# First hand-synchronised version of a pre-norm block: causal linear attention with 16 heads, then a top-2-of-8 expert FFN using split fp16 matmuls

A Trainium2 kernel in raw Bass, reviewed for correctness before it was run.

## The reference

~~~python
import numpy as np
import jax
import jax.numpy as jnp
def _softmax(x, axis=-1):
    return jax.nn.softmax(x, axis=axis)
def _gelu(x):
    return jax.nn.gelu(x, approximate=True)
def _silu(x):
    return jax.nn.silu(x)
def _sigmoid(x):
    return jax.nn.sigmoid(x)
def _layernorm(x, axis=-1, eps=1e-05):
    m = jnp.mean(x, axis=axis, keepdims=True)
    v = jnp.var(x, axis=axis, keepdims=True)
    return (x - m) / jnp.sqrt(v + eps)
def _scatter_add(tgt, idx, src, axis=0):
    return tgt.at[idx].add(src)
def _segment_sum(src, seg, n):
    return jax.ops.segment_sum(src, seg, n)
kernel_name = 'mk_seq_preln_d1_jaxref_r8_93ebb0'
def setup_inputs(seed: int=0):
    np.random.seed(seed)
    _w = jnp.asarray
    def _L0_attn_setup():
        import jax, jax.numpy as jnp
        import numpy as np
        from jax import lax
        N_EMBD = 128
        N_HEAD = 16
        HEAD_DIM = N_EMBD // N_HEAD
        EPS = 1e-06
        B, T = (4, 256)
        def _feature_map(x):
            return jax.nn.elu(x) + 1.0
        key = jax.random.key(seed)
        ks = jax.random.split(key, 5)
        scale = 1.0 / np.sqrt(N_EMBD)
        return {'x': jax.random.normal(ks[0], (B, T, N_EMBD), jnp.float32), 'W_attn': jax.random.normal(ks[1], (N_EMBD, 3 * N_EMBD), jnp.float32) * scale, 'b_attn': jax.random.normal(ks[2], (3 * N_EMBD,), jnp.float32) * 0.01, 'W_proj': jax.random.normal(ks[3], (N_EMBD, N_EMBD), jnp.float32) * scale, 'b_proj': jax.random.normal(ks[4], (N_EMBD,), jnp.float32) * 0.01}
    _L0_attn_in = _L0_attn_setup()
    def _L0_ffn_setup():
        import jax, jax.numpy as jnp
        import numpy as np
        B, S, D = (4, 256, 128)
        EXP = 4
        H = EXP * D
        E = 8
        TOP_K = 2
        key = jax.random.key(seed)
        ks = jax.random.split(key, 8)
        scale1 = 1.0 / np.sqrt(D)
        scale2 = 1.0 / np.sqrt(H)
        x = jax.random.normal(ks[0], (B, S, D), dtype=jnp.float32)
        W1 = jax.random.uniform(ks[1], (E, D, H), jnp.float32, -scale1, scale1)
        b1 = jax.random.uniform(ks[2], (E, H), jnp.float32, -scale1, scale1)
        W2 = jax.random.uniform(ks[3], (E, H, D), jnp.float32, -scale2, scale2)
        b2 = jax.random.uniform(ks[4], (E, D), jnp.float32, -scale2, scale2)
        Wr = jax.random.uniform(ks[5], (D, E), jnp.float32, -scale1, scale1)
        br = jax.random.uniform(ks[6], (E,), jnp.float32, -scale1, scale1)
        return {'input_emb': x, 'W1': W1, 'b1': b1, 'W2': W2, 'b2': b2, 'Wr': Wr, 'br': br}
    _L0_ffn_in = _L0_ffn_setup()
    _d = {'L0_attn_x': _L0_attn_in['x'], 'L0_attn_W_attn': _L0_attn_in['W_attn'], 'L0_attn_b_attn': _L0_attn_in['b_attn'], 'L0_attn_W_proj': _L0_attn_in['W_proj'], 'L0_attn_b_proj': _L0_attn_in['b_proj'], 'L0_ffn_W1': _L0_ffn_in['W1'], 'L0_ffn_b1': _L0_ffn_in['b1'], 'L0_ffn_W2': _L0_ffn_in['W2'], 'L0_ffn_b2': _L0_ffn_in['b2'], 'L0_ffn_Wr': _L0_ffn_in['Wr'], 'L0_ffn_br': _L0_ffn_in['br']}
    _x0 = _d['L0_attn_x']
    _d['L0_attn_x'] = jax.random.normal(jax.random.fold_in(jax.random.key(seed), 1), (16, 256, 128), dtype=_x0.dtype)
    del _x0
    return _d
def reference(L0_attn_x, L0_attn_W_attn, L0_attn_b_attn, L0_attn_W_proj, L0_attn_b_proj, L0_ffn_W1, L0_ffn_b1, L0_ffn_W2, L0_ffn_b2, L0_ffn_Wr, L0_ffn_br):
    def _L0_attn_ref(x, W_attn, b_attn, W_proj, b_proj):
        import jax, jax.numpy as jnp
        import numpy as np
        from jax import lax
        N_EMBD = 128
        N_HEAD = 16
        HEAD_DIM = N_EMBD // N_HEAD
        EPS = 1e-06
        B, T = (4, 256)
        def _feature_map(x):
            return jax.nn.elu(x) + 1.0
        Bb, Tt, C = x.shape
        qkv = x @ W_attn + b_attn
        q, k, v = jnp.split(qkv, 3, axis=-1)
        def to_heads(t):
            return t.reshape(Bb, Tt, N_HEAD, HEAD_DIM).transpose(1, 0, 2, 3)
        q = _feature_map(to_heads(q))
        k = _feature_map(to_heads(k))
        v = to_heads(v)
        def step(carry, inp):
            kv, ksum = carry
            qt, kt, vt = inp
            kv = kv + kt[..., :, None] * vt[..., None, :]
            ksum = ksum + kt
            num = jnp.einsum('bhi,bhij->bhj', qt, kv)
            den = jnp.einsum('bhi,bhi->bh', qt, ksum)[..., None] + EPS
            return ((kv, ksum), num / den)
        init = (jnp.zeros((Bb, N_HEAD, HEAD_DIM, HEAD_DIM), x.dtype), jnp.zeros((Bb, N_HEAD, HEAD_DIM), x.dtype))
        _, y = lax.scan(step, init, (q, k, v))
        y = y.transpose(1, 0, 2, 3).reshape(Bb, Tt, C)
        return y @ W_proj + b_proj
    def _L0_ffn_ref(input_emb, W1, b1, W2, b2, Wr, br):
        import jax, jax.numpy as jnp
        import numpy as np
        B, S, D = (4, 256, 128)
        EXP = 4
        H = EXP * D
        E = 8
        TOP_K = 2
        logits = jnp.einsum('bsd,de->bse', input_emb, Wr) + br
        route_w = jax.nn.softmax(logits, axis=-1)
        _, topk_idx = jax.lax.top_k(route_w, TOP_K)
        mask = jax.nn.one_hot(topk_idx, E, dtype=route_w.dtype).sum(-2)
        routed = route_w * mask
        routed = routed / routed.sum(axis=-1, keepdims=True)
        h = jax.nn.relu(jnp.einsum('bsd,edh->ebsh', input_emb, W1) + b1[:, None, None, :])
        expert_out = jnp.einsum('ebsh,ehd->ebsd', h, W2) + b2[:, None, None, :]
        return jnp.einsum('bse,ebsd->bsd', routed, expert_out)
    x = L0_attn_x
    x = x + _L0_attn_ref(_layernorm(x, axis=-1), L0_attn_W_attn, L0_attn_b_attn, L0_attn_W_proj, L0_attn_b_proj)
    x = x + _L0_ffn_ref(_layernorm(x, axis=-1), L0_ffn_W1, L0_ffn_b1, L0_ffn_W2, L0_ffn_b2, L0_ffn_Wr, L0_ffn_br)
    return x
_drawn_inputs = setup_inputs
def setup_inputs(seed=0):
    import zlib
    import numpy as np
    out = dict(_drawn_inputs(seed))
    spreads = {}
    factors = {'L0_attn_b_attn': 3.594, 'L0_attn_b_proj': 3.761, 'L0_ffn_b1': 3.826, 'L0_ffn_b2': 3.225}
    for name, (base, spread) in spreads.items():
        noise = np.random.default_rng([zlib.crc32(name.encode()), seed]).standard_normal(out[name].shape)
        drawn = base * np.exp(spread * noise) if base else spread * noise
        out[name] = jnp.asarray(drawn.astype(out[name].dtype))
    for name, factor in factors.items():
        out[name] = (out[name] * factor).astype(out[name].dtype)
    return out
~~~

## The kernel

A first version; none has passed the check yet.

The kernel keeps the residual stream in SBUF and runs LayerNorm, QKV, elu+1 features, a triangular-matmul prefix sum of k⊗v, projection, a second LayerNorm, a router and eight dense experts. All five engines are ordered by explicit semaphores, and the DVE pre-credits some of these so that double buffers start out free. Expert matmuls use fp16 high and low parts with power-of-two scales computed on chip. Large early buffers (`qk`, `vaug`, `nd`, `kv_s`) are reused as FFN storage.

~~~python
from contextlib import ExitStack
import concourse.bass as bass
from concourse import mybir
F32 = mybir.dt.float32
F16 = mybir.dt.float16
BF16 = mybir.dt.bfloat16
I32 = mybir.dt.int32
ALU = mybir.AluOpType
ACT = mybir.ActivationFunctionType
AX = mybir.AxisListType
def block_kernel(nc, x_d, wqkv_d, bqkv_d, wproj_d, bproj_d, w1_d, b1_d, w2_d, b2_d, wr_d, br_d, out_d):
    P = 128
    SEQS, T, D = x_d.shape
    NT = SEQS * T // P
    U = SEQS
    TPU = T // P
    H, DH = 16, D // 16
    E, _, HID = w1_d.shape
    HC = HID // P
    DV = DH + 1
    KV = DV * DH
    LN_EPS, DEN_EPS = 1e-5, 1e-6
    LOADS = 4
    TPL = NT // LOADS
    assert TPU == 2 and D == P and U % 2 == 0
    HEADS = [(0, 6), (6, 11), (11, 16)]
    X_SCALE = 2.0 ** 11
    W_TOP = 2.0 ** 9
    H_TOP = 2.0 ** 14
    TOK = 512
    NB = NT * P // TOK
    SUB = TOK // P
    xv = x_d.rearrange("s (a p) d -> p (s a) d", p=P)
    ov = out_d.rearrange("s (a p) d -> p (s a) d", p=P)
    with ExitStack() as ctx:
        def sb(name, shape, dt=F32):
            return ctx.enter_context(nc.sbuf_tensor(name, shape, dt))
        def sem(name):
            return ctx.enter_context(nc.semaphore(name))
        ps = ctx.enter_context(nc.psum_tensor("ps", [P, 8, 512], F32))
        x = sb("x", [P, NT, D])
        wqkv = sb("wqkv", [P, 3 * D])
        bqkv = sb("bqkv", [P, 3 * D])
        wproj = sb("wproj", [P, D])
        bproj = sb("bproj", [P, D])
        wr = sb("wr", [P, E])
        br = sb("br", [P, E])
        w1h = sb("w1h", [P, E, HID], F16)
        w1l = sb("w1l", [P, E, HID], F16)
        w2h = sb("w2h", [P, E, HC, D], F16)
        w2l = sb("w2l", [P, E, HC, D], F16)
        wf = sb("wf", [P, 2, E * HID])
        b1r = sb("b1r", [E * HC, P])
        b1T = sb("b1T", [P, E * HC])
        b1s = sb("b1s", [P, E * HC])
        b2p = sb("b2p", [3, E, D], BF16)
        ones3 = sb("ones3", [3, P], BF16)
        ident = sb("ident", [P, P])
        tri = sb("tri", [P, P])
        ones = sb("ones", [P, P])
        neghalf = sb("neghalf", [P, NT])
        iota_i = sb("iota_i", [P, E], I32)
        iota = sb("iota", [P, E])
        st = sb("st", [P, NT, 6])
        lnt = sb("lnt", [P, 7, NT])
        rstd = sb("rstd", [P, 2, NT])
        xn_s = sb("xn_s", [P, 2, TPU, D])
        xT_s = sb("xT_s", [P, 2, T])
        work = sb("work", [P, 2 * H * KV])
        qk = sb("qk", [P, NT, 2 * D])
        vaug = sb("vaug", [P, NT, H, DV])
        kv_s = sb("kv_s", [P, 2, TPU, H, KV])
        nd = sb("nd", [P, NT, H * DV])
        rd = sb("rd", [P, NT, H])
        lg = sb("lg", [P, NT, E])
        r8 = sb("r8", [P, 5, NT, E])
        r1 = sb("r1", [P, 8, NT])
        routed = sb("routed", [P, NT, E])
        b2hml = sb("b2hml", [1, 3, E * D], BF16)
        sc = sb("sc", [P, 24])
        ndf = nd[:, :, :].rearrange("p t n -> p (t n)")
        xTh = ndf[:, 0:NT * P // 2].bitcast(F16)
        xTl = ndf[:, NT * P // 2:NT * P].bitcast(F16)
        kvf = kv_s[:, :, :, :, :].rearrange("p b a h n -> p (b a h n)")
        b2r, b2s, b2f = (kvf[0:1, n * E * D:(n + 1) * E * D] for n in range(3))
        te = work[:, 0:4 * T * 2].rearrange("p (w a t d) -> p w a t d", w=2, a=2, t=TPU)
        t_s, e_s = te[:, 0], te[:, 1]
        m_s = work[:, :].rearrange("p (a n) -> p a n", a=2)
        h32 = qk[:, 0:16, :].rearrange("p (b c n) d -> p b c (n d)", b=2, c=HC)
        hh = vaug[:, 0:15, :, :].rearrange("p t h d -> p (t h d)")[:, 0:2048].bitcast(F16).rearrange(
            "p (b c n) -> p b c n", b=2, c=HC)
        hl = vaug[:, 15:31, :, :].rearrange("p t h d -> p (t h d)")[:, 0:2048].bitcast(F16).rearrange(
            "p (b c n) -> p b c n", b=2, c=HC)
        x_in = [sem(f"x_in{g}") for g in range(LOADS)]
        wq_in = sem("wq_in")
        w1_in = sem("w1_in")
        w2_in = sem("w2_in")
        small_in = [sem(f"small_in{g}") for g in range(7)]
        const_done = sem("const_done")
        chain = sem("chain")
        pchain = sem("pchain")
        achain = sem("achain")
        stats_done = sem("stats_done")
        rstd_done = sem("rstd_done")
        bn_done = sem("bn_done")
        norm_done = sem("norm_done")
        xT_done = sem("xT_done")
        xT_out = sem("xT_out")
        qkv_done = sem("qkv_done")
        qkv_free = sem("qkv_free")
        t_done = sem("t_done")
        relu_done = sem("relu_done")
        exp_done = sem("exp_done")
        phi_done = sem("phi_done")
        kv_done = sem("kv_done")
        pfx_done = sem("pfx_done")
        m_done = sem("m_done")
        red_done = sem("red_done")
        xb_done = sem("xb_done")
        y_done = sem("y_done")
        yT_done = sem("yT_done")
        yT_out = sem("yT_out")
        proj_done = sem("proj_done")
        x2_done = sem("x2_done")
        var2_done = sem("var2_done")
        norm2_done = sem("norm2_done")
        x2T_done = sem("x2T_done")
        x2T_out = sem("x2T_out")
        xh_done = sem("xh_done")
        xl_done = sem("xl_done")
        lg_done = sem("lg_done")
        lgs_done = sem("lgs_done")
        gap_done = sem("gap_done")
        gexp_done = sem("gexp_done")
        routed_done = sem("routed_done")
        b1T_done = sem("b1T_done")
        b1T_out = sem("b1T_out")
        wabs_done = sem("wabs_done")
        wmax_done = sem("wmax_done")
        wall_done = sem("wall_done")
        scale_done = sem("scale_done")
        whi_done = sem("whi_done")
        wlo_done = sem("wlo_done")
        b2_done = sem("b2_done")
        b2_in = sem("b2_in")
        up_done = sem("up_done")
        relu1_done = sem("relu1_done")
        hi_done = sem("hi_done")
        lo_done = sem("lo_done")
        down_done = sem("down_done")
        acc_done = sem("acc_done")
        out_done = sem("out_done")
        block = ctx.enter_context(nc.Block())
        def units(eng, body, first, end):
            with eng.Fori(first // 2, end // 2) as it:
                for par in range(2):
                    body(it * 2 + par, par)
        def tiles(t, u):
            return t[:, bass.ds(u * TPU, TPU)]
        @block.sync
        def _(sp):
            for g in range(LOADS):
                sp.dma_start(x[:, g * TPL:(g + 1) * TPL, :], xv[:, g * TPL:(g + 1) * TPL, :]).then_inc(x_in[g], 16)
            sp.dma_start(wf[:, 0, :].rearrange("p (e h) -> p e h", e=E), w1_d.rearrange("e d h -> d e h")).then_inc(w1_in, 16)
            sp.dma_start(wf[:, 1, :].rearrange("p (e c d) -> p e c d", e=E, c=HC),
                         w2_d.rearrange("e (c p) d -> p e c d", p=P)).then_inc(w2_in, 16)
            sp.wait_ge(pfx_done, NT + 2)
            sp.dma_start(b2r, b2_d.rearrange("e d -> (e d)").unsqueeze(0)).then_inc(small_in[6], 16)
            sp.wait_ge(b2_done, 1)
            for r in range(3):
                sp.dma_start(b2p[r:r + 1, :, :].rearrange("p e d -> p (e d)"), b2hml[0:1, r, :]).then_inc(b2_in, 16)
            for b in range(NB):
                sp.wait_ge(acc_done, (b + 1) * E * SUB + 2 * SUB)
                sp.dma_start(ov[:, b * SUB:(b + 1) * SUB, :], x[:, b * SUB:(b + 1) * SUB, :]).then_inc(out_done, 16)
            sp.wait_ge(out_done, 16 * NB)
        @block.gpsimd
        def _(pool):
            nc.gpsimd.memset(ident[:], 0.0).then_inc(pchain, 1)
            nc.gpsimd.memset(ones[:], 1.0).then_inc(pchain, 1)
            nc.gpsimd.memset(ones3[:], 1.0).then_inc(const_done, 1)
            nc.gpsimd.memset(neghalf[:], -0.5).then_inc(const_done, 1)
            nc.gpsimd.memset(vaug[:, :, :, DH:DV], 1.0).then_inc(const_done, 1)
            nc.gpsimd.iota(iota_i[:], [[1, E]], base=0, channel_multiplier=0).then_inc(pchain, 1)
            pool.wait_ge(pchain, 3)
            nc.gpsimd.affine_select(out=ident[:], in_=ident[:], compare_op=ALU.not_equal, fill=1.0, base=0,
                                    pattern=[[-1, P]], channel_multiplier=1).then_inc(const_done, 1)
            nc.gpsimd.affine_select(out=tri[:], in_=ones[:], compare_op=ALU.is_ge, fill=0.0, base=0,
                                    pattern=[[1, P]], channel_multiplier=-1).then_inc(const_done, 1)
            nc.gpsimd.tensor_copy(iota[:], iota_i[:]).then_inc(const_done, 1)
            pool.wait_ge(const_done, 6)
            pool.wait_ge(stats_done, 1)
            nc.gpsimd.tensor_tensor(rstd[:, 0, :], lnt[:, 4, :], neghalf[:], ALU.pow).then_inc(rstd_done, 1)
            def kv_products(u, par):
                pool.wait_ge(phi_done, u + 3)
                pool.wait_ge(pfx_done, u * 2 + 2)
                for a in range(TPU):
                    k = qk[:, bass.ds(u * TPU + a, 1), D:2 * D].rearrange("p a (h i) -> p (a h) i", i=DH)
                    v = vaug[:, bass.ds(u * TPU + a, 1), :, :].rearrange("p a h j -> p (a h) j")
                    nc.gpsimd.tensor_tensor(kv_s[:, par, a].rearrange("p h (j i) -> p h j i", j=DV),
                                            k.unsqueeze(2).broadcast_to([P, H, DV, DH]),
                                            v.unsqueeze(3).broadcast_to([P, H, DV, DH]), ALU.mult).then_inc(kv_done, 1)
            units(pool, kv_products, 0, U // 2)
            pool.wait_ge(wmax_done, 3)
            nc.gpsimd.partition_all_reduce(sc[:, 4:7], sc[:, 0:3], P, bass.bass_isa.ReduceOp.max).then_inc(wall_done, 1)
            units(pool, kv_products, U // 2, U)
            pool.wait_ge(small_in[1], 16)
            for g in range(LOADS):
                xg = x[:, g * TPL:(g + 1) * TPL, :]
                nc.gpsimd.tensor_tensor(xg, xg, bproj[:, :].unsqueeze(1).broadcast_to([P, TPL, D]), ALU.add).then_inc(xb_done, 1)
            pool.wait_ge(var2_done, 1)
            nc.gpsimd.tensor_tensor(rstd[:, 1, :], lnt[:, 4, :], neghalf[:], ALU.pow).then_inc(rstd_done, 1)
        @block.scalar
        def _(act):
            act.dma_start(wqkv[:, :], wqkv_d).then_inc(wq_in, 16)
            act.dma_start(bqkv[:, :], bqkv_d.partition_broadcast(P)).then_inc(small_in[0], 16)
            act.dma_start(bproj[:, :], bproj_d.partition_broadcast(P)).then_inc(small_in[1], 16)
            act.dma_start(wproj[:, :], wproj_d).then_inc(small_in[2], 16)
            act.dma_start(wr[:, :], wr_d).then_inc(small_in[3], 16)
            act.dma_start(br[:, :], br_d.partition_broadcast(P)).then_inc(small_in[4], 16)
            act.dma_start(b1r[:, :], b1_d.rearrange("e (c p) -> (e c) p", p=P)).then_inc(small_in[5], 16)
            act.wait_ge(b1T_done, 1)
            nc.scalar.activation(b1T[:, :], ps[:, 6, 0:E * HC], ACT.Copy).then_inc(b1T_out, 1)
            act.wait_ge(b1T_out, 1)
            def copy_xT(u, par):
                act.wait_ge(xT_done, u + 1)
                nc.scalar.activation(xT_s[:, par, :], ps[:, par, 0:T], ACT.Copy).then_inc(xT_out, 1)
            copy_xT(0, 0)
            copy_xT(1, 1)
            def features(it, last):
                for par in range(2):
                    u = it * 2 + par
                    act.wait_ge(t_done, u + 1)
                    nc.scalar.activation(e_s[:, par], t_s[:, par], ACT.Relu, scale=-1.0).then_inc(relu_done, 1)
                    act.wait_ge(relu_done, u + 1)
                    nc.scalar.activation(e_s[:, par], e_s[:, par], ACT.Exp, scale=-1.0).then_inc(exp_done, 1)
                if not last:
                    for par in range(2):
                        copy_xT(it * 2 + par + 2, par)
            with act.Fori(0, U // 2 - 1) as it:
                features(it, False)
            features(U // 2 - 1, True)
            act.wait_ge(w1_in, 16)
            nc.scalar.activation(w1h[:].rearrange("p e h -> p (e h)").bitcast(BF16), wf[:, 0], ACT.Abs).then_inc(wabs_done, 1)
            act.wait_ge(w2_in, 16)
            nc.scalar.activation(w2h[:].rearrange("p e c d -> p (e c d)").bitcast(BF16), wf[:, 1], ACT.Abs).then_inc(wabs_done, 1)
            nc.scalar.activation(b1s[:], b1T[:], ACT.Abs).then_inc(wabs_done, 1)
            act.wait_ge(scale_done, 1)
            nc.scalar.activation(w1h[:].rearrange("p e h -> p (e h)"), wf[:, 0], ACT.Copy, scale=sc[:, 12:13]).then_inc(whi_done, 1)
            nc.scalar.activation(w2h[:].rearrange("p e c d -> p (e c d)"), wf[:, 1], ACT.Copy, scale=sc[:, 13:14]).then_inc(whi_done, 1)
            nc.scalar.activation(b1s[:], b1T[:], ACT.Copy, scale=sc[:, 17:18]).then_inc(achain, 1)
            def copy_yT(u, par):
                act.wait_ge(yT_done, u + 1)
                act.wait_ge(proj_done, u + 1)
                nc.scalar.activation(xT_s[:, par, :], ps[:, par, 0:T], ACT.Copy).then_inc(yT_out, 1)
            units(act, copy_yT, 0, U)
            def copy_x2T(u, par):
                act.wait_ge(x2T_done, u + 1)
                act.wait_ge(lg_done, u + 1)
                act.wait_ge(xl_done, u + 1)
                nc.scalar.activation(xT_s[:, par, :], ps[:, 4 + par, 0:T], ACT.Copy).then_inc(x2T_out, 1)
                nc.scalar.activation(xTh[:, bass.ds(u * T, T)], ps[:, 4 + par, 0:T], ACT.Copy, scale=X_SCALE).then_inc(xh_done, 1)
            units(act, copy_x2T, 0, U)
            act.wait_ge(gap_done, 1)
            nc.scalar.activation(r1[:, 4, :], r1[:, 3, :], ACT.Exp).then_inc(gexp_done, 1)
            act.wait_ge(achain, 1)
            def hidden(b, e):
                for c in range(HC):
                    n = b * (E * HC) + (e * HC + c)
                    act.wait_ge(up_done, n + 1)
                    act.wait_ge(lo_done, n + 1)
                    nc.scalar.activation(h32[:, e % 2, c], ps[:, c, :], ACT.Relu, bias=b1s[:, e * HC + c:e * HC + c + 1],
                                         scale=sc[:, 18:19]).then_inc(relu1_done, 1)
                    act.wait_ge(relu1_done, n + HC + 1)
                    act.wait_ge(down_done, b * E + (e + 1))
                    nc.scalar.activation(hh[:, e % 2, c], h32[:, e % 2, c], ACT.Copy).then_inc(hi_done, 1)
            with act.Fori(0, NB) as b:
                for e in range(E):
                    hidden(b, e)
        @block.vector
        def _(dve):
            count = {"chain": 0}
            def link(ins):
                count["chain"] += 1
                ins.then_inc(chain, 1)
                dve.wait_ge(chain, count["chain"])
            for s, n in ((qkv_free, 4), (phi_done, 2), (pfx_done, 2), (m_done, 2), (red_done, 2), (proj_done, 2), (lg_done, 2),
                         (xl_done, 2), (x2_done, 2), (lgs_done, 2), (relu1_done, HC), (lo_done, 2 * HC), (down_done, 2),
                         (acc_done, 2 * SUB)):
                dve.sem_inc(s, n)
            for g in range(LOADS):
                dve.wait_ge(x_in[g], 16)
                with dve.Fori(0, TPL // 4) as i:
                    for j in range(4):
                        t = i * 4 + (j + g * TPL)
                        nc.vector.bn_stats(st[:, bass.ds(t, 1), :].rearrange("p a s -> p (a s)"),
                                           x[:, bass.ds(t, 1), :].rearrange("p a d -> p (a d)")).then_inc(bn_done, 1)
            dve.wait_ge(bn_done, NT)
            def moments():
                me, qe, mo, qo = (st[:, :, c] for c in (1, 2, 4, 5))
                nc.vector.tensor_tensor(lnt[:, 0, :], me, mo, ALU.add)
                link(nc.vector.tensor_tensor(lnt[:, 1, :], me, mo, ALU.subtract))
                nc.vector.tensor_tensor(lnt[:, 2, :], qe, qo, ALU.add)
                link(nc.vector.scalar_tensor_tensor(out=lnt[:, 5, :], in0=lnt[:, 1, :], scalar=0.25, in1=lnt[:, 1, :],
                                                    op0=ALU.mult, op1=ALU.mult))
                nc.vector.tensor_scalar(lnt[:, 3, :], lnt[:, 0, :], 0.5, None, ALU.mult)
                link(nc.vector.scalar_tensor_tensor(out=lnt[:, 6, :], in0=lnt[:, 2, :], scalar=1.0 / D, in1=lnt[:, 5, :],
                                                    op0=ALU.mult, op1=ALU.add))
                return nc.vector.tensor_scalar(lnt[:, 4, :], lnt[:, 6, :], LN_EPS, None, ALU.add)
            moments().then_inc(stats_done, 1)
            dve.wait_ge(stats_done, 1)
            dve.wait_ge(rstd_done, 1)
            def norm(u, par, which, done):
                for a in range(TPU):
                    t = u * TPU + a
                    ins = nc.vector.tensor_scalar(xn_s[:, par, a], x[:, bass.ds(t, 1), :].rearrange("p a d -> p (a d)"),
                                                  lnt[:, 3, bass.ds(t, 1)], rstd[:, which, bass.ds(t, 1)],
                                                  ALU.subtract, ALU.mult)
                ins.then_inc(done, 1)
            norm(0, 0, 0, norm_done)
            norm(1, 1, 0, norm_done)
            dve.wait_ge(small_in[0], 16)
            dve.wait_ge(const_done, 6)
            def project_in(it, last):
                for par in range(2):
                    u = it * 2 + par
                    pq = ps[:, 2 + 2 * par:4 + 2 * par, :]
                    dve.wait_ge(qkv_done, u + 1)
                    dve.wait_ge(phi_done, u + 1)
                    nc.vector.tensor_tensor(t_s[:, par], pq[:, :, 0:2 * D],
                                            bqkv[:, 0:2 * D].unsqueeze(1).broadcast_to([P, TPU, 2 * D]),
                                            ALU.add).then_inc(t_done, 1)
                    nc.vector.tensor_tensor(tiles(vaug, u)[:, :, :, 0:DH],
                                            pq[:, :, 2 * D:3 * D].rearrange("p a (h j) -> p a h j", j=DH),
                                            bqkv[:, 2 * D:3 * D].rearrange("p (h j) -> p h j", j=DH).unsqueeze(1)
                                            .broadcast_to([P, TPU, H, DH]), ALU.add).then_inc(qkv_free, 2)
                if not last:
                    for par in range(2):
                        norm(it * 2 + par + 2, par, 0, norm_done)
                for par in range(2):
                    u = it * 2 + par
                    dve.wait_ge(exp_done, u + 1)
                    nc.vector.scalar_tensor_tensor(out=tiles(qk, u), in0=t_s[:, par], scalar=0.0, in1=e_s[:, par],
                                                   op0=ALU.max, op1=ALU.add).then_inc(phi_done, 1)
            with dve.Fori(0, U // 2 - 1) as it:
                project_in(it, False)
            project_in(U // 2 - 1, True)
            for n, w in enumerate((w1h[:].rearrange("p e h -> p (e h)").bitcast(BF16),
                                   w2h[:].rearrange("p e c d -> p (e c d)").bitcast(BF16), b1s[:])):
                dve.wait_ge(wabs_done, n + 1)
                nc.vector.tensor_reduce(sc[:, n:n + 1], w, AX.X, ALU.max).then_inc(wmax_done, 1)
            def attend(u, par):
                for a in range(TPU):
                    t = u * TPU + a
                    dve.wait_ge(pfx_done, t + 3)
                    dve.wait_ge(red_done, t + 1)
                    q = qk[:, bass.ds(t, 1), 0:D].rearrange("p a (h i) -> p (a h) i", i=DH)
                    for g, (h0, h1) in enumerate(HEADS):
                        n = h1 - h0
                        ins = nc.vector.tensor_tensor(
                            m_s[:, a, h0 * KV:h1 * KV].rearrange("p (h j i) -> p h j i", j=DV, i=DH),
                            ps[:, 3 * a + g, 0:n * KV].rearrange("p (h j i) -> p h j i", j=DV, i=DH),
                            q[:, h0:h1, :].unsqueeze(2).broadcast_to([P, n, DV, DH]), ALU.mult)
                    ins.then_inc(m_done, 1)
                for a in range(TPU):
                    t = u * TPU + a
                    dve.wait_ge(m_done, t + 3)
                    nc.vector.tensor_reduce(nd[:, bass.ds(t, 1), :].rearrange("p a n -> p (a n)"),
                                            m_s[:, a].rearrange("p (n i) -> p n i", i=DH), AX.X, ALU.add).then_inc(red_done, 1)
            dve.wait_ge(phi_done, U + 2)
            units(dve, attend, 0, U)
            dve.wait_ge(wall_done, 1)
            i32 = lambda a, b: sc[:, a:b].bitcast(I32)
            EXPONENT = 0x7F800000
            link(nc.vector.tensor_scalar(sc[:, 8:10], sc[:, 4:6], 1e-18, None, ALU.max))
            link(nc.vector.tensor_scalar(i32(10, 12), i32(8, 10), EXPONENT, None, ALU.bitwise_and))
            link(nc.vector.reciprocal(sc[:, 8:10], sc[:, 10:12]))
            link(nc.vector.tensor_scalar(sc[:, 12:14], sc[:, 8:10], W_TOP, None, ALU.mult))
            link(nc.vector.scalar_tensor_tensor(out=sc[:, 14:15], in0=sc[:, 10:11], scalar=2.0 * D, in1=sc[:, 6:7],
                                                op0=ALU.mult, op1=ALU.add))
            link(nc.vector.tensor_scalar(i32(15, 16), i32(14, 15), EXPONENT, None, ALU.bitwise_and))
            link(nc.vector.reciprocal(sc[:, 16:17], sc[:, 15:16]))
            link(nc.vector.tensor_scalar(sc[:, 17:18], sc[:, 16:17], H_TOP, None, ALU.mult))
            nc.vector.scalar_tensor_tensor(out=sc[:, 18:19], in0=sc[:, 17:18], scalar=1.0 / (W_TOP * X_SCALE),
                                           in1=sc[:, 10:11], op0=ALU.mult, op1=ALU.mult)
            link(nc.vector.tensor_tensor(sc[:, 19:20], sc[:, 17:18], sc[:, 13:14], ALU.mult))
            nc.vector.reciprocal(sc[:, 20:21], sc[:, 19:20]).then_inc(scale_done, 1)
            dve.wait_ge(red_done, NT + 2)
            ndv = nd[:, :, :].rearrange("p t (h j) -> p t h j", j=DV)
            link(nc.vector.tensor_scalar(rd[:, :, :], ndv[:, :, :, DH], DEN_EPS, None, ALU.add))
            link(nc.vector.reciprocal(rd[:, :, :], rd[:, :, :]))
            dve.wait_ge(xb_done, LOADS)
            def quotient(u, par):
                nc.vector.tensor_tensor(xn_s[:, par].rearrange("p a (h j) -> p a h j", j=DH),
                                        tiles(ndv, u)[:, :, :, 0:DH],
                                        tiles(rd, u).unsqueeze(3).broadcast_to([P, TPU, H, DH]), ALU.mult).then_inc(y_done, 1)
            quotient(0, 0)
            quotient(1, 1)
            def residual(it, last):
                for par in range(2):
                    u = it * 2 + par
                    dve.wait_ge(proj_done, u + 3)
                    nc.vector.tensor_tensor(tiles(x, u), ps[:, 2 + par, 0:T].rearrange("p (a d) -> p a d", a=TPU), tiles(x, u),
                                            ALU.add).then_inc(x2_done, 1)
                if not last:
                    for par in range(2):
                        quotient(it * 2 + par + 2, par)
                for par in range(2):
                    u = it * 2 + par
                    dve.wait_ge(x2_done, u + 3)
                    for a in range(TPU):
                        nc.vector.bn_stats(st[:, bass.ds(u * TPU + a, 1), :].rearrange("p a s -> p (a s)"),
                                           x[:, bass.ds(u * TPU + a, 1), :].rearrange("p a d -> p (a d)")).then_inc(bn_done, 1)
            with dve.Fori(0, U // 2 - 1) as it:
                residual(it, False)
            residual(U // 2 - 1, True)
            dve.wait_ge(bn_done, 2 * NT)
            moments().then_inc(var2_done, 1)
            dve.wait_ge(var2_done, 1)
            dve.wait_ge(small_in[6], 16)
            link(nc.vector.tensor_scalar(b2s, b2r, sc[0:1, 19:20], None, ALU.mult))
            link(nc.vector.tensor_copy(b2hml[:, 0], b2s))
            link(nc.vector.tensor_tensor(b2f, b2s, b2hml[:, 0], ALU.subtract))
            link(nc.vector.tensor_copy(b2hml[:, 1], b2f))
            nc.vector.tensor_tensor(b2hml[:, 2], b2f, b2hml[:, 1], ALU.subtract).then_inc(b2_done, 1)
            dve.wait_ge(b2_done, 1)
            dve.wait_ge(rstd_done, 2)
            norm(0, 0, 1, norm2_done)
            norm(1, 1, 1, norm2_done)
            dve.wait_ge(small_in[4], 16)
            def route(it, last):
                for par in range(2):
                    u = it * 2 + par
                    dve.wait_ge(x2T_out, u + 1)
                    dve.wait_ge(xh_done, u + 1)
                    nc.vector.scalar_tensor_tensor(out=xTl[:, bass.ds(u * T, T)], in0=xT_s[:, par], scalar=X_SCALE,
                                                   in1=xTh[:, bass.ds(u * T, T)], op0=ALU.mult,
                                                   op1=ALU.subtract).then_inc(xl_done, 1)
                if not last:
                    for par in range(2):
                        norm(it * 2 + par + 2, par, 1, norm2_done)
                for par in range(2):
                    u = it * 2 + par
                    dve.wait_ge(lg_done, u + 3)
                    nc.vector.tensor_tensor(tiles(lg, u), ps[:, 6 + par, 0:TPU * E].rearrange("p (a e) -> p a e", a=TPU),
                                            br[:, :].unsqueeze(1).broadcast_to([P, TPU, E]), ALU.add).then_inc(lgs_done, 1)
            with dve.Fori(0, U // 2 - 1) as it:
                route(it, False)
            route(U // 2 - 1, True)
            dve.wait_ge(lgs_done, U + 2)
            over_e = lambda a: a.unsqueeze(2).broadcast_to([P, NT, E])
            iota_t = iota[:, :].unsqueeze(1).broadcast_to([P, NT, E])
            def top(values, best, where, scratch, onehot):
                link(nc.vector.tensor_reduce(best, values, AX.X, ALU.max))
                link(nc.vector.tensor_tensor(scratch, values, over_e(best), ALU.is_equal))
                link(nc.vector.scalar_tensor_tensor(out=onehot, in0=iota_t, scalar=-float(E), in1=scratch,
                                                    op0=ALU.add, op1=ALU.mult))
                link(nc.vector.tensor_reduce(where, onehot, AX.X, ALU.min))
                link(nc.vector.tensor_scalar(where, where, float(E), None, ALU.add))
                link(nc.vector.tensor_tensor(onehot, iota_t, over_e(where), ALU.is_equal))
            top(lg[:, :, :], r1[:, 0, :], r1[:, 5, :], r8[:, 0], r8[:, 1])
            link(nc.vector.tensor_scalar(r8[:, 0], r8[:, 1], -1.0, 1.0, ALU.mult, ALU.add))
            link(nc.vector.tensor_tensor(r8[:, 2], lg[:, :, :], r8[:, 0], ALU.mult))
            link(nc.vector.scalar_tensor_tensor(out=r8[:, 2], in0=r8[:, 1], scalar=-3.4e38, in1=r8[:, 2],
                                                op0=ALU.mult, op1=ALU.add))
            top(r8[:, 2], r1[:, 1, :], r1[:, 6, :], r8[:, 0], r8[:, 3])
            nc.vector.tensor_tensor(r1[:, 3, :], r1[:, 1, :], r1[:, 0, :], ALU.subtract).then_inc(gap_done, 1)
            dve.wait_ge(gexp_done, 1)
            link(nc.vector.tensor_scalar(r1[:, 2, :], r1[:, 4, :], 1.0, None, ALU.add))
            link(nc.vector.reciprocal(r1[:, 7, :], r1[:, 2, :]))
            link(nc.vector.tensor_scalar(r1[:, 2, :], r1[:, 7, :], sc[:, 20:21], None, ALU.mult))
            link(nc.vector.tensor_tensor(r1[:, 7, :], r1[:, 2, :], r1[:, 4, :], ALU.mult))
            link(nc.vector.tensor_tensor(r8[:, 1], r8[:, 1], over_e(r1[:, 2, :]), ALU.mult))
            link(nc.vector.tensor_tensor(r8[:, 3], r8[:, 3], over_e(r1[:, 7, :]), ALU.mult))
            link(nc.vector.tensor_tensor(routed[:, :, :], r8[:, 1], r8[:, 3], ALU.add))
            for w, (hi, lo) in enumerate(((w1h[:].rearrange("p e h -> p (e h)"), w1l[:].rearrange("p e h -> p (e h)")),
                                          (w2h[:].rearrange("p e c d -> p (e c d)"), w2l[:].rearrange("p e c d -> p (e c d)")))):
                dve.wait_ge(whi_done, w + 1)
                nc.vector.scalar_tensor_tensor(out=lo, in0=wf[:, w], scalar=sc[:, 12 + w:13 + w], in1=hi,
                                               op0=ALU.mult, op1=ALU.subtract).then_inc(wlo_done, 1)
            def low(b, e):
                for c in range(HC):
                    n = b * (E * HC) + (e * HC + c)
                    dve.wait_ge(hi_done, n + 1)
                    dve.wait_ge(down_done, b * E + (e + 1))
                    nc.vector.tensor_tensor(hl[:, e % 2, c], h32[:, e % 2, c], hh[:, e % 2, c], ALU.subtract).then_inc(lo_done, 1)
            def gate(b, e):
                dve.wait_ge(down_done, b * E + (e + 3))
                for s in range(SUB):
                    t = b * SUB + s
                    dve.wait_ge(acc_done, (b * E + (e + 1)) * SUB + (s + 1))
                    xt = x[:, bass.ds(t, 1), :].rearrange("p a d -> p (a d)")
                    nc.vector.scalar_tensor_tensor(out=xt, in0=ps[:, 4 + e % 2, s * P:(s + 1) * P],
                                                   scalar=routed[:, bass.ds(t, 1), e], in1=xt,
                                                   op0=ALU.mult, op1=ALU.add).then_inc(acc_done, 1)
            with dve.Fori(0, NB) as b:
                for e in range(E):
                    low(b, e)
                    if e >= 1:
                        gate(b, e - 1)
                gate(b, E - 1)
        @block.tensor
        def _(pe):
            pe.wait_ge(const_done, 6)
            pe.wait_ge(small_in[5], 16)
            nc.tensor.transpose(ps[:, 6, 0:E * HC], b1r[:, :], ident[0:E * HC, 0:E * HC]).then_inc(b1T_done, 1)
            def turn(bank, par, done):
                for a in range(TPU):
                    ins = nc.tensor.transpose(ps[:, bank, a * P:(a + 1) * P], xn_s[:, par, a], ident[:, :])
                ins.then_inc(done, 1)
            def turn_x(u, par):
                pe.wait_ge(norm_done, u + 1)
                turn(par, par, xT_done)
            turn_x(0, 0)
            turn_x(1, 1)
            pe.wait_ge(wq_in, 16)
            def qkv(it, last):
                for par in range(2):
                    u = it * 2 + par
                    pe.wait_ge(xT_out, u + 1)
                    pe.wait_ge(qkv_free, u * 2 + 2)
                    for a in range(TPU):
                        ins = nc.tensor.matmul(ps[:, 2 + 2 * par + a, 0:3 * D], xT_s[:, par, a * P:(a + 1) * P], wqkv[:, :],
                                               start=True, stop=True)
                    ins.then_inc(qkv_done, 1)
                if not last:
                    for par in range(2):
                        turn_x(it * 2 + par + 2, par)
            with pe.Fori(0, U // 2 - 1) as it:
                qkv(it, False)
            qkv(U // 2 - 1, True)
            pe.wait_ge(qkv_free, 2 * U + 4)
            def prefix(u, par):
                for a in range(TPU):
                    pe.wait_ge(kv_done, u * TPU + (a + 1))
                    pe.wait_ge(m_done, u * TPU + (a + 1))
                    for g, (h0, h1) in enumerate(HEADS):
                        o = ps[:, 3 * a + g, 0:(h1 - h0) * KV]
                        kv = [kv_s[:, par, b, h0:h1, :].rearrange("p h n -> p (h n)") for b in range(TPU)]
                        if a == 1:
                            nc.tensor.matmul(o, ones[:, :], kv[0], start=True, stop=False)
                        ins = nc.tensor.matmul(o, tri[:, :], kv[a], start=(a == 0), stop=True)
                    ins.then_inc(pfx_done, 1)
            units(pe, prefix, 0, U)
            def turn_y(u, par):
                pe.wait_ge(y_done, u + 1)
                turn(par, par, yT_done)
            turn_y(0, 0)
            turn_y(1, 1)
            pe.wait_ge(small_in[2], 16)
            def proj(it, last):
                for par in range(2):
                    u = it * 2 + par
                    pe.wait_ge(yT_out, u + 1)
                    pe.wait_ge(x2_done, u + 1)
                    for a in range(TPU):
                        ins = nc.tensor.matmul(ps[:, 2 + par, a * P:(a + 1) * P], xT_s[:, par, a * P:(a + 1) * P], wproj[:, :],
                                               start=True, stop=True)
                    ins.then_inc(proj_done, 1)
                if not last:
                    for par in range(2):
                        turn_y(it * 2 + par + 2, par)
            with pe.Fori(0, U // 2 - 1) as it:
                proj(it, False)
            proj(U // 2 - 1, True)
            def turn_x2(u, par):
                pe.wait_ge(norm2_done, u + 1)
                turn(4 + par, par, x2T_done)
            turn_x2(0, 0)
            turn_x2(1, 1)
            pe.wait_ge(small_in[3], 16)
            def router(it, last):
                for par in range(2):
                    u = it * 2 + par
                    pe.wait_ge(x2T_out, u + 1)
                    pe.wait_ge(lgs_done, u + 1)
                    for a in range(TPU):
                        ins = nc.tensor.matmul(ps[:, 6 + par, a * E:(a + 1) * E], xT_s[:, par, a * P:(a + 1) * P], wr[:, :],
                                               start=True, stop=True)
                    ins.then_inc(lg_done, 1)
                if not last:
                    for par in range(2):
                        pe.wait_ge(xh_done, it * 2 + (par + 1))
                        turn_x2(it * 2 + par + 2, par)
            with pe.Fori(0, U // 2 - 1) as it:
                router(it, False)
            router(U // 2 - 1, True)
            pe.wait_ge(xl_done, U + 2)
            pe.wait_ge(wlo_done, 2)
            pe.wait_ge(b2_in, 16 * 3)
            def up(b, e):
                xh, xl = (v[:, bass.ds(b * TOK, TOK)] for v in (xTh, xTl))
                for c in range(HC):
                    n = b * (E * HC) + (e * HC + c)
                    pe.wait_ge(relu1_done, n + 1)
                    cs = slice(c * P, (c + 1) * P)
                    nc.tensor.matmul(ps[:, c, :], w1h[:, e, cs], xh, start=True, stop=False)
                    nc.tensor.matmul(ps[:, c, :], w1h[:, e, cs], xl, start=False, stop=False)
                    nc.tensor.matmul(ps[:, c, :], w1l[:, e, cs], xh, start=False, stop=True).then_inc(up_done, 1)
            def down(b, e):
                pe.wait_ge(acc_done, (b * E + (e + 1)) * SUB)
                pe.wait_ge(lo_done, (b * E + (e + 3)) * HC)
                for s in range(SUB):
                    o = ps[:, 4 + e % 2, s * P:(s + 1) * P]
                    tok = slice(s * P, (s + 1) * P)
                    nc.tensor.matmul(o, ones3[:, :], b2p[:, e, :], start=True, stop=False)
                    for c in range(HC):
                        nc.tensor.matmul(o, hh[:, e % 2, c, tok], w2h[:, e, c, :], start=False, stop=False)
                        nc.tensor.matmul(o, hh[:, e % 2, c, tok], w2l[:, e, c, :], start=False, stop=False)
                        ins = nc.tensor.matmul(o, hl[:, e % 2, c, tok], w2h[:, e, c, :], start=False, stop=(c == HC - 1))
                ins.then_inc(down_done, 1)
            with pe.Fori(0, NB) as b:
                up(b, 0)
                for e in range(E):
                    if e + 1 < E:
                        up(b, e + 1)
                    down(b, e)
_INS = ['L0_attn_x', 'L0_attn_W_attn', 'L0_attn_b_attn', 'L0_attn_W_proj', 'L0_attn_b_proj', 'L0_ffn_W1', 'L0_ffn_b1',
        'L0_ffn_W2', 'L0_ffn_b2', 'L0_ffn_Wr', 'L0_ffn_br']
def kernel(**inputs):
    import numpy as _np
    import concourse.bacc as _bacc
    from concourse import mybir as _mybir
    from concourse.bass_utils import run_bass_kernel_spmd as _run
    nc = _bacc.Bacc("TRN2", target_bir_lowering=False, num_devices=1)
    arrays, args = {}, []
    for name in _INS:
        a = _np.ascontiguousarray(inputs[name])
        arrays[f"in_{name}_dram"] = a
        args.append(nc.dram_tensor(f"in_{name}_dram", a.shape, _mybir.dt.from_np(a.dtype), kind="ExternalInput").ap())
    out = nc.dram_tensor("out_dram", inputs['L0_attn_x'].shape, F32, kind="ExternalOutput").ap()
    block_kernel(nc, *args, out)
    r = _run(nc, [arrays], core_ids=[0])
    return r.results[0]["out_dram"]
~~~

## The check

The check is the build for the chip, then a run in the instruction-level simulator with its race detector on. The run must end, and the outputs must be finite and agree with the reference within bounds. The ways it can end:

A. it passes
B. a data race: two accesses to the same memory (SBUF, PSUM or DRAM) that nothing orders, a PSUM bank conflict among them
C. a semaphore race: a wait that different increments can meet, or an increment or clear that is not ordered with a wait and can change what the wait sees
D. deadlock or hang: instructions wait on each other for ever, whether the build finds the cycle, the simulator stops, or the run times out
E. NaN or inf turns up in an output or on the way
F. wrong values: finite, but they differ from the reference by more than the check allows
G. a read of memory that was never written or still holds another tile's data, or an access out of bounds
H. the build refuses the kernel: no space, an operand or instruction that the hardware rules do not allow, or a check of the builder such as low-precision accumulation
I. the chip stops the program with an error

## The review, before the run

**Space.** The SBUF tensors add up to 210,656 bytes per partition. The Trainium skill's SBUF page gives about 208 KiB (212,992) usable, so about 2.3 KB is spare. `ps` takes all eight PSUM banks.

**QKV phase.** PE waits `qkv_free >= 2u+2`. With a credit of 4 and +2 per unit, this means unit u-2 has been read from banks 2+2·par and 3+2·par. The +2 sits on the later of the two DVE reads.
- `turn_x(u+2)` follows the `xT_out` waits, so banks 0 and 1 are free.
- `xn_s` is rewritten only after `qkv_done`.
- `t_s` and `e_s` are protected by `phi_done >= u+1`.

**Prefix and attend.** PE enters after `qkv_free >= 36`, which is 4+32. For tile t it waits `m_done >= t+1`; with credit 2, tile t-2 has left the same three banks.
- DVE waits `pfx_done >= t+3` and `red_done >= t+1`, which are exact.
- Pool waits `pfx_done >= 2u+2`, so the whole previous unit is consumed before `kv_s` is rewritten.
- Pool's mid-way `wmax_done` wait is safe, because DVE does those reductions before `attend`. No cycle.
- `tri[p,j]=1` for j≥p gives an inclusive prefix sum. Tile 1 adds `ones` against tile 0 with `start=False` on the second matmul.

**Projection, norm 2, router.** Pool adds `bproj` to `x` after the last `phi_done` (18), so every first-pass norm has finished reading. `residual` starts behind `xb_done`.
- `copy_x2T` waits on both `lg_done` and `xl_done` before touching `xT_s`.
- PE waits `xh_done` before reusing banks 4 and 5.

**FFN.** For n = 32b+4e+c:
- `up` waits `relu1_done >= n+1` (credit 4), so the same bank is drained.
- Relu waits `lo_done >= n+1` (credit 8), so `h32` from two experts back is free.
- `hh` and `hl` wait `down_done >= bE+e+1` (credit 2).
- `down` waits `lo_done >= (bE+e+3)*HC` and `acc_done >= (bE+e+1)*SUB`.
- `gate` waits for the previous expert's update of the same x tile.
- The interleave up(e+1), down(e) against low(e+1), gate(e) has no cycle.
- Stores wait 32(b+1)+8, the exact total.

**PSUM flags.** `down` opens four groups in one bank in sequence. The Trainium skill's PSUM page says a start clears the bank's written bits but leaves the data, so finished groups survive.

**Mixed increments.** `pfx_done`, `proj_done`, `lg_done`, `relu1_done` and `down_done` get a DVE credit and another engine's increments. In each case the other engine's first increment follows a DVE event issued after the credit, so the count is unambiguous.

**Aliases.** The b2 scratch in `kv_s` waits for `pfx_done >= 34`. fp16 x in `nd` follows all quotients. `h32`, `hh` and `hl` in `qk` and `vaug` follow all attention reads. `te` is dead before `m_s` is written. The three `b2p` DMAs share one semaphore but are waited on only at 48.

**Same-engine reads after writes.** DVE chains use `link`, never inside a hardware loop. Scalar uses `b1T_out`, `relu_done`, `achain` and `relu1_done`.

**Numerics.**
- exp(-relu(-t)) + max(t,0) equals elu+1.
- The variance combines even and odd halves as (qe+qo)/128 + 0.25(me-mo)².
- |xn|·2¹¹ is at most about 23,200, and scaled hidden values stay below 2¹⁵, so fp16 does not overflow.
- `sc[:,18]` undoes 2²⁰/2ᵏ, and `sc[:,20]` removes the output scale inside `routed`.
- First-index tie handling matches top_k. The -3.4e38 mask is finite.

**Least trust.** The builder has to accept some unusual forms. One is `rearrange("p a (h i) -> p (a h) i")` on half of a `qk` row, which merges a size-1 dim whose stride (256) is not 16·8. Others are register-offset pointer scalars, Pool `pow`, and the integer immediate `EXPONENT`. A size-1 merge addresses correctly, and the operands keep three free dims, so these look legal.

Chances: A 64%, B 6%, C 4%, D 4%, E 2%, F 6%, G 2%, H 11%, I 1%.

Forecast: A

## The result

The version passed the check.

## Why

The version passed its only run shown. The account below is traced from the code, and no run with a part left out is printed. Every effect of a slip named here is not run.

**Credits and totals.** The DVE adds starting counts with `dve.sem_inc(s, n)`, so a double buffer starts out free.
- `acc_done` begins at 2*SUB = 8, and each block adds E*SUB = 32. The store waits `(b + 1) * E * SUB + 2 * SUB`, the exact total after block b.
- Without `2 * SUB`, the first store's wait of 32 would be met after 24 accumulations. Two experts' updates would then be unordered with the store.

**FFN buffers.** For hidden chunk n, `act.wait_ge(lo_done, n + 1)` with credit 8 means chunk n-8 has been subtracted. That chunk was the last user of the same `h32` slot.
- `pe.wait_ge(relu1_done, n + 1)` with credit 4 frees bank c from chunk n-4.
- `down` waits `(b * E + (e + 1)) * SUB` on `acc_done`, so the expert two back has left bank 4 + e%2.
- A credit of `3 * HC` on `lo_done` would let Relu write `h32` while the DVE could still be reading it.

**Engine order in the FFN.** PE issues up(e+1) before down(e), and the DVE issues low(e+1) before gate(e). low(e+1) waits, directly or through ScalarE, on up(e+1) and on the low and down steps at least two experts back. Neither engine waits on something behind its own position.

**Accumulation groups.** `down` finishes each 128-column group before the next one starts in the same bank. A start clears the bank's written bits but not its data, so finished sums remain. With the `s` loop inside the `c` loop, a later start would clear an open group's bits, and that group's next matmul would overwrite its partial sum.

In `prefix`, tile 1 starts with `ones` and continues with `start=(a == 0)`, which is False there. A constant True would drop tile 0 from the prefix.

**Attention hand-over.** `prefix` waits `m_done >= t+1` (credit 2), so tile t-2 has left the three banks. `pool.wait_ge(pfx_done, u * 2 + 2)` means all earlier units were consumed before `kv_s` is rewritten. This is stricter than two buffers need.

The Pool waits on `wmax_done` halfway. The DVE performs those reductions before `attend`, so that wait closes no cycle.

**First-phase `xT_s`.** `copy_xT` has no wait of its own on the matmul that read the slot. It is covered twice. `features` has already waited `t_done`, which follows `qkv_done`, and `xT_done` for unit u+2 comes from a transpose behind unit u's matmuls on PE.

**Aliases.** `b2r` is loaded after `pfx_done` reaches NT+2 = 34, so every read of `kv_s` is over. `xTh` and `xTl` lie over `nd`, whose last readers, the quotients, precede the second norm.

**Numbers.** |xn| is at most about √128, so times 2¹¹ it stays near 23,200. `sc[:,14]` bounds the hidden value by 2D times the weight exponent plus the largest |b1|, so scaled hidden values stay below 2¹⁵. Both fit fp16. `sc[:, 20:21]`, folded into `routed`, removes the output scale. The router matmul uses fp32 operands.

**Not settled.** The pass gives no error margin. It does not show whether each wait is needed, or whether the split low parts are needed to meet the bounds.

## On a chip

The pass gives no timing; the Trainium skill's page "ScalarE: Activation LUTs" measures Exp as inexact on trn2 (up to 165 ULP), and a small change upstream could flip a near-tied top-2 choice. Groups such as the three multiplies of `attend`, which increment `m_done` only on the last one, rely on Vector instructions finishing in order; the code assumes this order, and no chip run is shown.

## The review in hindsight

The forecast was right. What decided it was turning the buffer waits it listed into the index of the last finished user, with the credit included: `lo_done >= n+1` with credit 8, `acc_done` at 32(b+1)+8, `pfx_done` at 34. It also checked that the five semaphores with two incrementing engines cannot be met in the wrong mix.

At least two points were left implicit. The review did not say what protects `xT_s` in the first phase, where `copy_xT` carries no wait on `qkv_done`; `t_done` and the order of PE's instructions cover it. It also relied on a semaphore on the last of several instructions covering the earlier ones, as in `moments`, `attend` and the `qkv_free` increment, without stating that assumption.

The largest remaining doubt, 11% on a build refusal, concerned, among other forms, the size-1 merge in `rearrange("p a (h i) -> p (a h) i", i=DH)` and the register-offset scalars. The review judged them legal from their addressing and dimension count, and the build accepted them.

## What to carry to other kernels

In a hand-synchronised kernel with starting credits, rewrite every wait as "the last user finished is number n minus k" and compare k with the buffer depth; check that a final wait equals credit plus all increments. When several DMAs in flight together share one semaphore, wait only for their full total, as with `b2_in` at 48 here, because partial counts do not tell which DMA has landed. When several accumulation groups share a PSUM bank, finish each one before the next start, because a start clears the written bits of the whole bank in the quadrants it writes.
